# A change to a kernel

A Trainium2 kernel in raw Bass. Each change is traced through the code before it is run; then its result is given, and at the end why.

## The inputs

From the reference program:

~~~python
kernel_name = 'mk_gnn_resnorm_d2_gnn_r32_6c0a6a'
~~~

The reference program's inputs, by name, type and shape:

~~~text
x: float32 [3125, 128]
src: int32 [50000]
dst: int32 [50000]
edge_weight: float32 [50000]
L0_gnn_W_msg: float32 [128, 128]
L0_gnn_b_msg: float32 [128]
L0_gnn_W_ih: float32 [384, 128]
L0_gnn_W_hh: float32 [384, 128]
L0_gnn_b_ih: float32 [384]
L0_gnn_b_hh: float32 [384]
L1_gnn_We0: float32 [256, 128]
L1_gnn_be0: float32 [128]
L1_gnn_Wn0: float32 [256, 128]
L1_gnn_bn0: float32 [128]
L1_gnn_We1: float32 [384, 128]
L1_gnn_be1: float32 [128]
L1_gnn_Wn1: float32 [256, 128]
L1_gnn_bn1: float32 [128]
L1_gnn_We2: float32 [384, 128]
L1_gnn_be2: float32 [128]
L1_gnn_Wn2: float32 [256, 128]
L1_gnn_bn2: float32 [128]
~~~

## The kernel

This version passes the check below. Parts that the changes do not touch are left out, as marked.

~~~python
from contextlib import ExitStack
import concourse.bass as bass
from concourse import mybir
F32 = mybir.dt.float32
BF16 = mybir.dt.bfloat16
F16 = mybir.dt.float16
I32 = mybir.dt.int32
U32 = mybir.dt.uint32
ALU = mybir.AluOpType
ACT = mybir.ActivationFunctionType
AXIS_X = mybir.AxisListType.X
P = 128
NODES = 3125
EDGES = 50000
D = 128
GRU_STEPS = 5
EPS = 1e-5
WINDOWS = -(-NODES // P)
# ... lines 19 to 36 stand in the diff
    def on(self, ins):
        self.n += 1
        ins.then_inc(self.sem, 1)
        return self.base + self.n
def build(nc, x, xT, src, dst, edge_weight, W_msgT, b_msg, W_ihT, W_hhT, b_ih, b_hh,
          We0, be0, Wn0, bn0, We1, be1, Wn1, bn1, We2, be2, Wn2, bn2, out, debug=None):
    ctx = ExitStack()
    with ctx:
        psum = ctx.enter_context(nc.psum_tensor("psum", [P, 8, CHUNK], F32))
        def sb(name, shape, dt):
            return ctx.enter_context(nc.sbuf_tensor(name, shape, dt))
        keep = {
            "ident": sb("ident", [P, P], F32),
# ... lines 50 to 56 stand in the diff
        dst_rows = nc.dram_tensor("dst_rows", (STEPS * P,), BF16, kind="Internal").ap()
        tables = [nc.dram_tensor(f"{name}_table", (P, STEPS), dt, kind="Internal").ap()
                  for name, dt in (("src", I32), ("dst", F32), ("weight", F32))]
# ... lines 60 to 69 stand in the diff
                ("largest", [P, 3]))}
            step_tables(nc, src, dst, edge_weight, (xT, W_msgT, b_msg, W_ihT, W_hhT, b_ih, b_hh),
# ... lines 72 to 78 stand in the diff
            gated_steps(nc, psum, keep, hT, params, adj)
            if debug:
                debug("h5", nc, {"hT": hT})
        x1 = sb("x1", [P, WINDOWS, D], F32)
        add_and_norm(nc, "_0", x1, x, None, psum, keep, hT)
        if debug:
            debug("x1", nc, {"hT": hT})
        edge_layers(nc, ((We0, be0, Wn0, bn0), (We1, be1, Wn1, bn1), (We2, be2, Wn2, bn2)),
                    psum, keep, hT, dst_rows, tables, debug)
        add_and_norm(nc, "_1", x1, None, out, psum, keep, hT)
def clear_semaphores(nc):
    used = sorted(int(n) for n in nc.released_uncleared_semaphores)
    with nc.Block() as block:
        @block.sync
        def _(sp):
            start = 0
            for i in range(1, len(used) + 1):
                if i == len(used) or used[i] != used[i - 1] + 1:
                    sp.sem_clear(range(used[start], used[i - 1] + 1))
                    start = i
def step_tables(nc, src, dst, edge_weight, l0_inputs, psum, keep, hT, params, dst_rows, tables):
    xT, W_msgT, b_msg, W_ihT, W_hhT, b_ih, b_hh = l0_inputs
    with ExitStack() as ctx:
        def sb(name, shape, dt):
            return ctx.enter_context(nc.sbuf_tensor(name, shape, dt))
        def sem(name):
            return ctx.enter_context(nc.semaphore(name))
        W = WINDOWS
        whole = EDGES // P
        rest = EDGES - whole * P
        q_full = whole // P
        q_rows = whole - q_full * P
        raw = {n: sb(f"raw_{n}", [P, TCH, P], dt) for n, dt in
# ... lines 112 to 147 stand in the diff
        block = ctx.enter_context(nc.Block())
        @block.gpsimd
        def _(pool):
# ... lines 151 to 161 stand in the diff
            def after(ins):
# ... lines 163 to 296 stand in the diff
            for n, dram in (("dst", dst), ("src", src), ("weight", edge_weight)):
                full = dram[0:q_full * P * P].rearrange("(q r p) -> r q p", p=P, r=P)
                sp.dma_start(raw[n][:, 0:q_full, :], full).then_inc(edges_in[n], 16)
                part = dram[q_full * P * P:whole * P].rearrange("(r p) -> r p", p=P)
                sp.dma_start(raw[n][0:q_rows, q_full, :], part).then_inc(edges_in[n], 16)
                tail = dram[whole * P:EDGES].rearrange("(r p) -> r p", r=1)
                sp.dma_start(raw[n][q_rows:q_rows + 1, q_full, 0:rest], tail).then_inc(edges_in[n], 16)
            sp.dma_start(hT[:, 0:NODES], xT).then_inc(loads, 16)
            for name, dram in (("w_msg", W_msgT), ("w_ih", W_ihT), ("w_hh", W_hhT)):
                sp.dma_start(params[name][:], dram).then_inc(loads, 16)
            sp.dma_start(params["b_rep"][:], b_msg.rearrange("(a n) -> a n", a=1)
                         .broadcast_to([P, D])).then_inc(loads, 16)
# ... lines 309 to 311 left out
            sp.wait_ge(vec, done["tables"])
            for name, made in zip(tables, (src_e, dst_e, weight_e)):
                sp.dma_start(name, made[:]).then_inc(tables_out, 16)
            sp.wait_ge(vec, done["dst_t"])
            for q in range(TCH):
                n = min(P, STEPS - q * P)
                sp.dma_start(dst_rows[q * P * P:(q * P + n) * P].rearrange("(r p) -> r p", p=P),
                             dst_t[0:n, q, :]).then_inc(tables_out, 16)
            sp.wait_ge(tables_out, 16 * (TCH + 3))
            sp.wait_ge(loads, 7 * 16)
def build_adjacency(nc, psum, keep, adj):
    with ExitStack() as ctx:
        def sb(name, shape, dt):
# ... lines 325 to 426 stand in the diff
    return range(4 * g, min(4 * g + 4, WINDOWS))
def gated_steps(nc, psum, keep, hT, params, adj):
    with ExitStack() as ctx:
        def sb(name, shape, dt):
            return ctx.enter_context(nc.sbuf_tensor(name, shape, dt))
        def sem(name):
            return ctx.enter_context(nc.semaphore(name))
# ... lines 434 to 440 stand in the diff
        limits = sb("limits", [P, 3], F32)
        scales = sb("scales", [P, 2], F32)
        w_msg, w_ih, w_hh, b_rep, b_i, b_h = (
            params[k] for k in ("w_msg", "w_ih", "w_hh", "b_rep", "b_i", "b_h"))
        setup = sem("l0_setup")
        limit = sem("limit")
        messages = sem("messages")
        scaled = sem("scaled")
# ... lines 449 to 459 left out
        M_BANKS, AGG_BANK = (0, 1, 2), 3
        R_BANK, Z_BANK, IN_BANK, HN_BANK = 4, 5, 6, 7
        AHEAD = len(M_BANKS)
        EARLY = 5
        EXPONENT, TOP, TWICE = 0x7F800000, float((127 + 127 + 14) << 23), float((127 + 127) << 23)
        at = {}
        block = ctx.enter_context(nc.Block())
        @block.vector
        def _(dve):
            m = Marks(setup)
            def after(ins):
                dve.wait_ge(setup, m.on(ins))
            m.on(nc.vector.tensor_tensor(b_rz[:], b_i[:, 0:2], b_h[:, 0:2], ALU.add))
            dve.wait_ge(limit, 1)
            after(nc.vector.tensor_reduce(of_all[:], psum[0:3, R_BANK, 0:P], AXIS_X, ALU.max))
            at["spread3"] = m.on(nc.vector.tensor_scalar(spread3[:], keep["ident"][0:3, 0:3], of_all[:, 0:1],
                                                         None, ALU.mult))
            dve.wait_ge(limit, 2)
            after(nc.vector.tensor_copy(limits[:], psum[:, Z_BANK, 0:3]))
            after(nc.vector.tensor_scalar(limits[:, 0:1], limits[:, 0:1], 1.0, float(D), ALU.max, ALU.mult))
            after(nc.vector.scalar_tensor_tensor(out=limits[:, 0:1], in0=limits[:, 0:1],
                                                 scalar=limits[:, 1:2], in1=limits[:, 2:3],
                                                 op0=ALU.mult, op1=ALU.add))
            after(nc.vector.tensor_scalar(limits[:, 0:1], limits[:, 0:1], 1e-30, None, ALU.max))
            bits = scales[:].bitcast(I32)
            after(nc.vector.tensor_scalar(bits[:, 1:2], limits[:, 0:1].bitcast(I32), EXPONENT, None,
                                          ALU.bitwise_and))
            after(nc.vector.tensor_scalar(bits[:, 0:1], bits[:, 1:2], -1.0, TOP, ALU.mult, ALU.add))
# ... lines 488 to 490 left out
            dve.sem_inc(h_new, CHUNKS)
            def scale(s, g):
                k = len(group_tiles(g))
                dve.wait_ge(messages, s * CHUNKS + g + 1)
                nc.vector.scalar_tensor_tensor(
# ... lines 496 to 498 left out
                    op0=ALU.mult, op1=ALU.add).then_inc(scaled, 1)
            def split(s, g):
                k = len(group_tiles(g))
                dve.wait_ge(high, s * CHUNKS + g + 1)
                nc.vector.tensor_tensor(parts[:, 4 * g:4 * g + k, 1, :],
                                        scaled_m[:, g % 2, 0:k * P].rearrange("p (t d) -> p t d", d=P),
                                        parts[:, 4 * g:4 * g + k, 0, :], ALU.subtract).then_inc(low, 1)
# ... lines 506 to 515 left out
            def gate(at, cols, n_cols):
                h_c = hT[:, cols]
                first = at * 3 - 3
                dve.wait_ge(r_on, at)
                nc.vector.scalar_tensor_tensor(
                    out=n[:, 0:n_cols], in0=psum[:, HN_BANK, 0:n_cols], scalar=b_h[:, 2:3],
                    in1=r[:, 0:n_cols], op0=ALU.add, op1=ALU.mult).then_inc(inner, 1)
                dve.wait_ge(inner, first + 1)
                nc.vector.tensor_tensor(n[:, 0:n_cols], psum[:, IN_BANK, 0:n_cols], n[:, 0:n_cols],
                                        ALU.add).then_inc(n_pre, 1)
                dve.wait_ge(n_on, at)
                nc.vector.tensor_tensor(r[:, 0:n_cols], h_c, n[:, 0:n_cols],
                                        ALU.subtract).then_inc(inner, 1)
                dve.wait_ge(inner, first + 2)
                dve.wait_ge(z_on, at)
                nc.vector.tensor_tensor(r[:, 0:n_cols], r[:, 0:n_cols], z[:, 0:n_cols],
                                        ALU.mult).then_inc(inner, 1)
                dve.wait_ge(inner, first + 3)
                nc.vector.tensor_tensor(h_c, r[:, 0:n_cols], n[:, 0:n_cols],
                                        ALU.add).then_inc(h_new, 1)
                dve.wait_ge(h_new, at + CHUNKS)
# ... lines 537 to 553 left out
        def _(pe):
            def make_messages(s, g):
# ... lines 556 to 558 left out
                for i, t in enumerate(group_tiles(g)):
                    mm = nc.tensor.matmul(psum[:, M_BANKS[g % AHEAD], i * P:(i + 1) * P],
                                          hT[:, t * P:(t + 1) * P], w_msg[:], start=True, stop=True)
                mm.then_inc(messages, 1)
            def sum_over(cols, n_cols, windows):
                for w in windows:
                    for part in range(2):
                        mm = nc.tensor.matmul(psum[:, AGG_BANK, 0:n_cols], parts[:, w, part, :],
# ... lines 567 to 569 left out
            def sum_chunk(at, cols, n_cols):
                pe.wait_ge(agg_out, at - 1)
                sum_over(cols, n_cols, range(WINDOWS)).then_inc(summed, 1)
            def gate_products(at, slot, cols, n_cols):
                pe.wait_ge(h_new, at + CHUNKS - 1)
# ... lines 575 to 578 left out
                for bank, g, alone in ((R_BANK, 0, False), (Z_BANK, 1, False), (IN_BANK, 2, True)):
                    mm = nc.tensor.matmul(psum[:, bank, 0:n_cols], w_ih[:, g * D:(g + 1) * D],
# ... lines 581 to 584 left out
            nc.tensor.matmul(psum[:, Z_BANK, 0:3], keep["ones"][0:3, :], spread3[:],
                             start=True, stop=True).then_inc(limit, 1)
            def sum_groups(s, groups, to_make):
                for g in groups:
                    pe.wait_ge(low, s * CHUNKS + g + 1)
                    mm = sum_over(slice(0, CHUNK), CHUNK, group_tiles(g))
# ... lines 591 to 619 left out
        def _(act):
# ... lines 621 to 668 left out
def add_and_norm(nc, tag, v, base, result, psum, keep, hT):
    with ExitStack() as ctx:
        def sb(name, shape, dt):
            return ctx.enter_context(nc.sbuf_tensor(name + tag, shape, dt))
        def sem(name):
            return ctx.enter_context(nc.semaphore(name + tag))
        BATCHES = (range(0, 1), range(1, 3), range(3, 5), range(5, 7))
        stats = sb("stats", [P, WINDOWS, 6], F32)
        moments = sb("moments", [P, WINDOWS, 2], F32)
        spread = sb("spread", [P, WINDOWS], F32)
# ... lines 679 to 681 left out
        vec = sem("vec_n")
# ... lines 683 to 687 left out
        full = WINDOWS - 1
        at = {}
        def tiles(batch):
# ... lines 691 to 697 left out
        block = ctx.enter_context(nc.Block())
        @block.sync
        def _(sp):
            if base is not None:
                for b, batch in enumerate(BATCHES):
                    for to, dram in parts(base, batch):
                        if b == len(BATCHES) - 1:
                            sp.wait_ge(cleared, 1)
                        sp.dma_start(to, dram).then_inc(base_in[b], 16)
            if result is not None:
                n = 0
                for batch in BATCHES:
                    sp.wait_ge(scaled, tiles(batch)[-1] + 1)
                    for rows, dram in parts(result, batch):
                        sp.dma_start(dram, rows).then_inc(stored, 16)
                        n += 16
                sp.wait_ge(stored, n)
        @block.tensor
        def _(pe):
            for g in range(CHUNKS):
                for i, t in enumerate(group_tiles(g)):
                    mm = nc.tensor.transpose(psum[:, g, i * P:(i + 1) * P], hT[:, t * P:(t + 1) * P],
                                             keep["ident"][:])
                mm.then_inc(turned, 1)
            if result is None:
                for g in range(CHUNKS):
                    pe.wait_ge(scaled, group_tiles(g)[-1] + 1)
                    for i, t in enumerate(group_tiles(g)):
                        mm = nc.tensor.transpose(psum[:, g, i * P:(i + 1) * P], v[:, t, :],
                                                 keep["ident"][:])
                    mm.then_inc(back, 1)
        @block.vector
        def _(dve):
# ... lines 731 to 758 left out
        def _(act):
            nc.scalar.preload_act_table(ACT.Sqrt)
            for b, batch in enumerate(BATCHES):
                ts = slice(tiles(batch)[0], tiles(batch)[-1] + 1)
                act.wait_ge(vec, at[b])
                nc.scalar.activation(spread[:, ts], spread[:, ts], ACT.Sqrt).then_inc(rooted, 1)
            if result is None:
                for g in range(CHUNKS):
                    n = chunk_width(g)
                    act.wait_ge(back, g + 1)
                    nc.scalar.activation(hT[:, g * CHUNK:g * CHUNK + n], psum[:, g, 0:n],
                                         ACT.Copy).then_inc(back_out, 1)
def edge_layers(nc, weights, psum, keep, hT, dst_rows, tables, debug):
    with ExitStack() as ctx:
        def sb(name, shape, dt):
            return ctx.enter_context(nc.sbuf_tensor(name, shape, dt))
# ... lines 775 to 778 left out
            "weight": sb("weight", [P, STEPS], F32),
# ... lines 780 to 810 left out
def node_stage(nc, tag, update, products, psum, hT, t, p_dram, loads=(), tables=None,
               dst_rows=None):
    with ExitStack() as ctx:
        def sb(name, shape, dt):
            return ctx.enter_context(nc.sbuf_tensor(name + tag, shape, dt))
        def sem(name):
            return ctx.enter_context(nc.semaphore(name + tag))
# ... lines 818 to 829 left out
        pairs = [range(a, min(a + 2, WINDOWS)) for a in range(0, WINDOWS, 2)] if products else []
# ... lines 831 to 833 left out
        def bank(i, half):
            k = len(pairs[i])
            return psum[:, i % P_BANKS, 0:k * 2 * D].rearrange("p (k h d) -> p k h d", k=k, h=2)[:, :, half, :]
        block = ctx.enter_context(nc.Block())
        @block.sync
        def _(sp):
# ... lines 840 to 859 left out
        def _(pool):
            if products:
                if update:
                    pool.wait_ge(updated, CHUNKS)
                nc.gpsimd.memset(t["agg_t"][:], 0.0).then_inc(made, 1)
            if tables is not None:
                pool.wait_ge(tabs, 48)
        @block.tensor
        def _(pe):
# ... lines 869 to 882 left out
            for i, pair in enumerate(pairs):
# ... lines 884 to 888 left out
                for k, w in enumerate(pair):
                    mm = nc.tensor.matmul(psum[:, i % P_BANKS, k * 2 * D:(k + 1) * 2 * D],
# ... lines 891 to 895 left out
        def _(act):
# ... lines 897 to 920 left out
        def _(dve):
# ... lines 922 to 942 left out
def edge_pass(nc, tag, Wc, psum, keep, t, is_first, p_dram, e_before, e_after, next_loads):
    with ExitStack() as ctx:
        def sb(name, shape, dt):
            return ctx.enter_context(nc.sbuf_tensor(name + tag, shape, dt))
        def sem(name):
            return ctx.enter_context(nc.semaphore(name + tag))
        WIDE = QUAD * P
        ROWS, BEFORE, AFTER = 8, 4, 3
        AT_ONCE = 4
        w_c = sb("w_c", [P, D], F32)
        rows = sb("rows", [P, ROWS, WIDE], F32)
        before = sb("before", [P, BEFORE, WIDE], F32)
        after = sb("after", [P, AFTER, WIDE], F32)
# ... lines 956 to 963 left out
        spread = sem("spread")
# ... lines 965 to 978 left out
        block = ctx.enter_context(nc.Block())
        @block.gpsimd
        def _(pool):
            for q in range(QUADS):
                if q >= ROWS:
                    pool.wait_ge(summed, q - ROWS + 1)
                for m in range(QUAD):
                    s = q * QUAD + m
                    nc.gpsimd.indirect_dma_start(
                        out=rows[:, q % ROWS, m * D:(m + 1) * D], out_offset=None, in_=p_dram,
                        in_offset=bass.IndirectOffsetOnAxis(ap=t["src_i"][:, s:s + 1].bitcast(U32), axis=0),
                    ).then_inc(rows_in[q % ROWS], 16)
# ... lines 991 to 1061 left out
        def _(act):
            nc.scalar.preload_act_table(ACT.Relu)
            def relu(q):
                e = rows[:, q % ROWS, :]
                act.wait_ge(added, q + 1)
                nc.scalar.activation(e, e, ACT.Relu).then_inc(e_on, 1)
            def take(q):
                act.wait_ge(e_turned, q + 1)
                if q >= AFTER:
                    act.wait_ge(stored[q % AFTER], 16 * (q // AFTER))
                nc.scalar.activation(after[:, q % AFTER, :], psum[:, T_BANKS[q % len(T_BANKS)], 0:WIDE],
                                     ACT.Copy).then_inc(after_on, 1)
            for q in range(QUADS):
                relu(q)
                if e_after is not None and q >= 1:
                    take(q - 1)
            if e_after is not None:
                take(QUADS - 1)
# ... lines 1080 to 1085 left out
                nc.vector.tensor_scalar(hot, hot, keep["lane_f"][:, 0:1], None, ALU.is_equal
                                        ).then_inc(hot_t_on, 1)
            def weighted_hot(q, m):
                s = q * QUAD + m
                nc.vector.tensor_scalar(hot_w[:, q % 2, m, :], keep["col_f"][:], t["dst_loc"][:, s:s + 1],
                                        t["weight"][:, s:s + 1], ALU.is_equal, ALU.mult).then_inc(hot_on, 1)
# ... lines 1092 to 1134 left out
    laid = []
    for name in _INS:
        a = np.asarray(inputs[name])
        laid.append((name, np.ascontiguousarray(a.T if name in _TRANSPOSED else a)))
# ... lines 1139 to 1149 left out
~~~

## The check

Each version is built for the chip and then run in the instruction-level simulator with its race detector on. The run must end, and the outputs must be finite and agree with the reference within bounds. A version can fail by a data race, a semaphore race, a deadlock, NaN or inf, wrong values, a read of memory that it has not written, or a refusal by the build. The simulator fills memory that was never written with NaN and refuses most reads of bytes that still belong to an earlier tile. The race detector takes semaphore waits and drains, with what follows from them, as order. Queue order serves between TensorE's matmuls and transposes, except in the row-tile case below; on another engine it does not order a compute instruction's write after an earlier compute instruction's read, whatever the distance. It also counts as data races, when nothing orders them, two engines on one PSUM bank and 32-partition quadrant, reads included; two matmuls from different row tiles of one tiling mode into one bank and quadrant; and two Pool instructions in which different Q7 cores both read or both write the same 16 partitions, the cores being counted from each operand's start partition. A wait on an engine's compute instruction covers its earlier compute instructions. Most reads of SBUF or PSUM bytes last written under another tensor's name are refused, padding included.

## Change 1, to the kernel above

~~~diff
--- before.py
+++ after.py
@@ -19,18 +19,22 @@
 PADDED = WINDOWS * P
 LAST = NODES - (WINDOWS - 1) * P
 TILES = -(-EDGES // P)
-EVAC_DVE = (1, 3, 5)
 TCH = 4
-GROUP = 2
-MAX_PAIRS = -(-(EDGES // P + 4 * WINDOWS) // GROUP)
+SPANS = 8
+SPAN = -(-NODES // SPANS)
+BAND = P // SPANS
+BANDS = -(-NODES // BAND)
+BAND_STEPS = EDGES // P + BANDS
+HOT_BATCH = 8
+BAND_ROOM = -(-BAND_STEPS // HOT_BATCH) * HOT_BATCH
+SPAN_MUL, SPAN_SHIFT = 1341, 19
 QUAD = 4
 QUADS = -(-(EDGES // P + WINDOWS) // QUAD)
 STEPS = QUADS * QUAD
 HOT_CHUNKS = (0, 8, 32, 64, QUADS)
 CHUNK = 512
 CHUNKS = -(-NODES // CHUNK)
-CENTER = NODES // 2
-NO_NODE = 100000.0
+NO_NODE = 4095
 class Marks:
     def __init__(self, sem, base=0):
         self.sem, self.base, self.n = sem, base, 0
@@ -50,7 +54,6 @@
             "ones": sb("ones", [P, P], F32),
             "lane_f": sb("lane_f", [P, 1], F32),
             "col_f": sb("col_f", [P, P], F32),
-            "pairs_i": sb("pairs_i", [1, WINDOWS, 3], I32),
             "win_i": sb("win_i", [1, STEPS], I32),
         }
         hT = sb("hT", [P, PADDED], F32)
@@ -60,10 +63,12 @@
         with ExitStack() as l0:
             def l0_sb(name, shape, dt):
                 return l0.enter_context(nc.sbuf_tensor(name, shape, dt))
-            for name in ("src_c", "dst_c"):
-                keep[name] = l0_sb(name, [P, STEPS], F32)
-            keep["node_room"] = l0_sb("node_h", [P, 3 * CHUNK * 2 + P], F16)
-            keep["node_h"] = keep["node_room"][:, 0:PADDED]
+            keep["band_i"] = l0_sb("band_i", [1, BAND_ROOM], I32)
+            keep["band_end"] = l0_sb("band_end", [1, BANDS], I32)
+            room = keep["gate_room"] = l0_sb("gate_room", [P, 3 * CHUNK], F32)
+            keep["place_f"] = room[:, 0:BAND_ROOM]
+            keep["key_h"] = room[:, BAND_ROOM:2 * BAND_ROOM].bitcast(F16)[:, 0:BAND_ROOM]
+            keep["span_h"] = room[:, 2 * BAND_ROOM:3 * CHUNK].bitcast(F16)[:, 0:SPAN]
             params = {name: l0_sb(name, shape, F32) for name, shape in (
                 ("w_msg", [P, D]), ("w_ih", [P, 3 * D]), ("w_hh", [P, 3 * D]),
                 ("b_rep", [P, D]), ("b_i", [P, 3]), ("b_h", [P, 3]),
@@ -72,7 +77,7 @@
                         psum, keep, hT, params, dst_rows, tables)
             if debug:
                 debug("tables", nc, keep)
-            adj = l0_sb("adj", [P, WINDOWS, NODES], F16)
+            adj = l0_sb("adj", [P, WINDOWS, SPANS * SPAN], F16)
             build_adjacency(nc, psum, keep, adj)
             if debug:
                 debug("adj", nc, {"adj": adj})
@@ -112,36 +117,38 @@
                (("dst", I32), ("src", I32), ("weight", F32))}
         rows = {"dst": sb("rows_dst", [P, TCH, P], F32), "src": sb("rows_src", [P, TCH, P], F32),
                 "weight": raw["weight"]}
-        dst_h = sb("dst_h", [P, TCH * P], F16)
-        counts = sb("counts", [P, W + 1], F32)
-        step_f = sb("step_f", [P, STEPS], F32)
+        rows["key"] = sb("rows_key", [P, TCH, P], F32)
+        rows["place"] = sb("rows_place", [P, TCH, P], F32)
+        span_i = sb("span_i", [P, TCH, P], I32)
+        HALF = BANDS // 2
+        OTHERS = W - 1
+        step_f = sb("step_f", [P, BAND_ROOM], F32)
+        step_i = sb("step_i", [P, BAND_ROOM], I32)
         lane_i = sb("lane_i", [P, 1], I32)
-        tri = sb("tri", [P, P], F32)
-        edge_i = sb("edge_i", [W, 2], I32)
-        edge_f = sb("edge_f", [W, 2], F32)
-        size_f = sb("size_f", [W, 1], F32)
-        size_i = sb("size_i", [W, 1], I32)
-        size_g = sb("size_g", [W, 1], F32)
-        bounds = sb("bounds", [W, 5], F32)
+        lane_q = sb("lane_q", [P, TCH], F32)
+        band_start = sb("band_start", [P, BANDS], F32)
+        full_below = sb("full_below", [P, TCH, BANDS], F32)
+        first_step = sb("first_step", [P, 3], F32)
+        reached = sb("reached", [P, 2, BAND_ROOM], F32)
+        reached_w = sb("reached_w", [P, STEPS], F32)
+        band_of = sb("band_of", [P, BAND_ROOM], F32)
+        band_tile = sb("band_tile", [P, BAND_ROOM], F32)
+        win_of = sb("win_of", [P, STEPS], F32)
+        win_tile = sb("win_tile", [P, STEPS], F32)
+        pick = sb("pick", [P, TCH, BAND_ROOM], F32)
+        pick_w = sb("pick_w", [P, TCH, STEPS], F32)
         src_e = sb("src_e", [P, STEPS], I32)
         dst_e = sb("dst_e", [P, STEPS], F32)
         weight_e = sb("weight_e", [P, STEPS], F32)
-        flags = sb("flags", [W, 2, STEPS], F32)
-        names = sb("names", [W, P], F32)
-        tile_of = sb("tile_of", [P, STEPS], F32)
-        lane_q = sb("lane_q", [P, TCH], F32)
-        pick = sb("pick", [P, TCH, STEPS], F32)
-        below = pick[:].rearrange("p q s -> p (q s)")[:, 0:TCH * P].bitcast(F16)[:, 0:TCH * P]
-        step_i = pick[:, TCH - 1, :].bitcast(I32)
         dst_t = sb("dst_t", [P, TCH, P], BF16)
         edges_in = {n: sem(f"{n}_in") for n in raw}
         padded = sem("padded")
         iotas = sem("iotas")
         vec = sem("vec")
-        small = sem("small")
+        counted = sem("counted")
+        spread = sem("spread_t")
         picked = sem("picked")
         turned = sem("turned")
-        raw_turned = sem("raw_turned")
         loads = sem("l0_loads")
         tables_out = sem("tables_out")
         done = {}
@@ -151,11 +158,13 @@
             nc.gpsimd.memset(raw["dst"][:, TCH - 1, :], int(NO_NODE)).then_inc(padded, 1)
             nc.gpsimd.memset(raw["src"][:, TCH - 1, :], 0).then_inc(padded, 1)
             nc.gpsimd.memset(raw["weight"][:, TCH - 1, :], 0.0).then_inc(padded, 1)
-            nc.gpsimd.iota(step_i, [[1, STEPS]], 0, 0).then_inc(iotas, 1)
+            nc.gpsimd.iota(step_i[:], [[1, BAND_ROOM]], 0, 0).then_inc(iotas, 1)
             nc.gpsimd.iota(lane_i[:], [[0, 1]], 0, 1).then_inc(iotas, 1)
             nc.gpsimd.memset(keep["ones"][:], 1.0).then_inc(iotas, 1)
-            nc.gpsimd.iota(keep["node_h"], [[1, PADDED]], -CENTER, 0,
+            nc.gpsimd.iota(keep["span_h"], [[1, SPAN]], 0, 0,
                            allow_small_or_imprecise_dtypes=True).then_inc(iotas, 1)
+        def over_banks(bank, n):
+            return psum[:, bank:bank + 2, :].rearrange("p b c -> p (b c)")[:, 0:n]
         @block.vector
         def _(dve):
             v = Marks(vec)
@@ -163,134 +172,136 @@
                 dve.wait_ge(vec, v.on(ins))
             dve.wait_ge(iotas, 3)
             v.on(nc.vector.memset(dst_t[:, TCH - 1, :], 0.0))
-            v.on(nc.vector.tensor_copy(step_f[:], step_i))
+            v.on(nc.vector.tensor_copy(step_f[:], step_i[:]))
             v.on(nc.vector.tensor_copy(keep["lane_f"][:], lane_i[:]))
-            v.on(nc.vector.memset(counts[:, 0:1], 0.0))
             after(nc.vector.tensor_copy(keep["col_f"][:], step_i[:, 0:P]))
             v.on(nc.vector.tensor_scalar(keep["ident"][:], keep["col_f"][:], keep["lane_f"][:, 0:1],
                                          None, ALU.is_equal))
-            v.on(nc.vector.tensor_scalar(tri[:], keep["col_f"][:], keep["lane_f"][:, 0:1],
-                                         None, ALU.is_gt))
-            v.on(nc.vector.tensor_scalar(names[:], keep["ones"][0:W, :], keep["lane_f"][0:W, 0:1],
-                                         None, ALU.mult))
             for q in range(TCH):
                 v.on(nc.vector.tensor_scalar(lane_q[:, q:q + 1], keep["lane_f"][:], float(q * P), None,
                                              ALU.add))
+            v.on(nc.vector.tensor_scalar(band_start[:], step_f[:, 1:1 + BANDS], float(BAND), None, ALU.mult))
             dve.wait_ge(edges_in["dst"], 48)
-            after(nc.vector.tensor_scalar(dst_h[:], raw["dst"][:].rearrange("p q c -> p (q c)"),
-                                          -float(CENTER), 2000.0, ALU.add, ALU.min))
-            for w in range(1, W + 1):
-                after(nc.vector.tensor_scalar(below, dst_h[:], float(w * P - CENTER), 0.0, ALU.is_lt,
-                                              ALU.add, accum_out=counts[:, w:w + 1]))
-            done["counts"] = v.n
+            after(nc.vector.tensor_copy(rows["dst"][:], raw["dst"][:]))
+            for q in range(TCH):
+                v.on(nc.vector.tensor_scalar(full_below[:, q, :], band_start[:],
+                                             rows["dst"][:, q, P - 1:P], None, ALU.is_gt))
+            done["full"] = v.n
             dve.wait_ge(edges_in["src"], 48)
-            v.on(nc.vector.tensor_copy(rows["src"][:], raw["src"][:]))
-            v.on(nc.vector.tensor_copy(rows["dst"][:], raw["dst"][:]))
-            dve.wait_ge(small, 1)
-            after(nc.vector.tensor_copy(edge_i[:], psum[0:W, 0, 0:2]))
-            after(nc.vector.tensor_scalar(edge_i[:], edge_i[:], P.bit_length() - 1, None,
-                                          ALU.logical_shift_right))
-            after(nc.vector.tensor_copy(edge_f[:], edge_i[:]))
-            after(nc.vector.tensor_tensor(size_f[:], edge_f[:, 1:2], edge_f[:, 0:1], ALU.subtract))
-            after(nc.vector.tensor_scalar(size_i[:], size_f[:], float(GROUP), float(2 * GROUP),
-                                          ALU.add, ALU.max))
-            after(nc.vector.tensor_scalar(size_i[:], size_i[:], GROUP.bit_length() - 1, None,
-                                          ALU.logical_shift_right))
-            v.on(nc.vector.tensor_copy(size_g[:], size_i[:]))
-            done["sizes"] = v.n
-            after(nc.vector.tensor_scalar(bounds[:, 0:2], edge_f[:], keep["lane_f"][0:W, 0:1], None, ALU.add))
-            after(nc.vector.tensor_scalar(bounds[:, 1:2], bounds[:, 1:2], 1.0, None, ALU.add))
-            v.on(nc.vector.tensor_scalar(flags[:, 0, :], step_f[0:W, :], bounds[:, 0:1], None, ALU.is_ge))
-            after(nc.vector.tensor_scalar(flags[:, 1, :], step_f[0:W, :], bounds[:, 1:2], None,
-                                          ALU.is_lt))
-            after(nc.vector.tensor_tensor(flags[:, 1, :], flags[:, 1, :], flags[:, 0, :], ALU.mult))
-            done["flags"] = v.n
-            dve.wait_ge(small, 2)
-            v.on(nc.vector.tensor_copy(bounds[:, 2:3], psum[0:W, 1, 0:1]))
-            v.on(nc.vector.tensor_tensor(bounds[:, 3:4], psum[0:W, 1, 0:1], size_g[:], ALU.add))
-            v.on(nc.vector.scalar_tensor_tensor(out=bounds[:, 4:5], in0=psum[0:W, 1, 0:1],
-                                                scalar=float(GROUP), in1=edge_f[:, 0:1],
-                                                op0=ALU.mult, op1=ALU.subtract))
-            done["pairs"] = v.n
-            dve.wait_ge(small, 3)
-            v.on(nc.vector.tensor_copy(keep["win_i"][:], psum[0:1, 3, 0:STEPS]))
-            after(nc.vector.scalar_tensor_tensor(out=tile_of[:], in0=psum[:, 3, 0:STEPS], scalar=-1.0,
+            after(nc.vector.tensor_scalar(span_i[:], raw["src"][:], float(SPAN_MUL), None, ALU.mult))
+            after(nc.vector.tensor_scalar(span_i[:], span_i[:], SPAN_SHIFT, None, ALU.logical_shift_right))
+            v.on(nc.vector.scalar_tensor_tensor(out=rows["place"][:], in0=span_i[:], scalar=-float(SPAN),
+                                                in1=raw["src"][:], op0=ALU.mult, op1=ALU.add))
+            v.on(nc.vector.scalar_tensor_tensor(out=rows["key"][:], in0=raw["dst"][:], scalar=float(SPANS),
+                                                in1=span_i[:], op0=ALU.mult, op1=ALU.add))
+            dve.wait_ge(counted, 1)
+            for i, n in ((0, HALF), (1, HALF), (2, OTHERS)):
+                v.on(nc.vector.tensor_scalar(first_step[0:n, i:i + 1], psum[0:n, 0, i:i + 1],
+                                             keep["lane_f"][0:n, 0:1], 1.0 + (HALF if i == 1 else 0),
+                                             ALU.add, ALU.add))
+            dve.wait_ge(vec, v.n)
+            for i in range(2):
+                v.on(nc.vector.tensor_scalar(reached[0:HALF, i, :], step_f[0:HALF, :],
+                                             first_step[0:HALF, i:i + 1], None, ALU.is_ge))
+            done["reached"] = v.n
+            v.on(nc.vector.tensor_scalar(reached_w[0:OTHERS, :], step_f[0:OTHERS, 0:STEPS],
+                                         first_step[0:OTHERS, 2:3], None, ALU.is_ge))
+            done["reached_w"] = v.n
+            v.on(nc.vector.tensor_tensor(keep["band_end"][:], psum[0:1, 0, 4:4 + BANDS],
+                                         step_f[0:1, 1:1 + BANDS], ALU.add))
+            dve.wait_ge(spread, 1)
+            after(nc.vector.scalar_tensor_tensor(out=band_tile[:], in0=over_banks(1, BAND_ROOM), scalar=-1.0,
                                                  in1=step_f[:], op0=ALU.mult, op1=ALU.add))
             for q in range(TCH):
-                v.on(nc.vector.tensor_scalar(pick[:, q, :], tile_of[:], lane_q[:, q:q + 1], None,
+                v.on(nc.vector.tensor_scalar(pick[:, q, :], band_tile[:], lane_q[:, q:q + 1], None,
                                              ALU.is_equal))
             done["pick"] = v.n
-            dve.wait_ge(vec, v.n)
-            after(nc.vector.tensor_copy(tile_of[:], psum[:, 3, 0:STEPS]))
-            dve.wait_ge(small, 4)
-            for i in range(3):
-                v.on(nc.vector.tensor_copy(keep["pairs_i"][:, :, i], psum[0:1, 2, i * W:(i + 1) * W]))
+            v.on(nc.vector.tensor_copy(band_of[:], over_banks(1, BAND_ROOM)))
+            v.on(nc.vector.tensor_scalar(keep["band_i"][:], over_banks(1, BAND_ROOM)[0:1, :], 1.0, None,
+                                         ALU.add))
+            dve.wait_ge(spread, 2)
+            after(nc.vector.scalar_tensor_tensor(out=win_tile[:], in0=psum[:, 3, 0:STEPS], scalar=-1.0,
+                                                 in1=step_f[:, 0:STEPS], op0=ALU.mult, op1=ALU.add))
+            for q in range(TCH):
+                v.on(nc.vector.tensor_scalar(pick_w[:, q, :], win_tile[:], lane_q[:, q:q + 1], None,
+                                             ALU.is_equal))
+            done["pick_w"] = v.n
+            v.on(nc.vector.tensor_copy(win_of[:], psum[:, 3, 0:STEPS]))
+            v.on(nc.vector.tensor_copy(keep["win_i"][:], psum[0:1, 3, 0:STEPS]))
+            v.on(nc.vector.tensor_copy(rows["src"][:], raw["src"][:]))
+            done["rows"] = v.n
+            dve.wait_ge(picked, 1)
+            v.on(nc.vector.scalar_tensor_tensor(out=keep["key_h"], in0=band_of[:], scalar=-float(P),
+                                                in1=over_banks(4, BAND_ROOM), op0=ALU.mult, op1=ALU.add))
+            done["key"] = v.n
+            dve.wait_ge(picked, 2)
+            v.on(nc.vector.tensor_copy(keep["place_f"][:, 0:BAND_STEPS], over_banks(6, BAND_STEPS)))
+            done["place"] = v.n
             dve.wait_ge(loads, 7 * 16)
             v.on(nc.vector.memset(hT[:, NODES:PADDED], 0.0))
             for i, of in enumerate((hT[:, 0:NODES], params["w_msg"][:], params["b_rep"][:])):
                 v.on(nc.vector.tensor_reduce(params["largest"][:, i:i + 1], of, AXIS_X, ALU.max,
                                              apply_absolute_value=True))
-            dve.wait_ge(picked, 1)
+            dve.wait_ge(picked, 3)
             after(nc.vector.scalar_tensor_tensor(
-                out=dst_e[:], in0=tile_of[:], scalar=-float(P), in1=psum[:, 5, 0:STEPS],
+                out=dst_e[:], in0=win_of[:], scalar=-float(P), in1=psum[:, 4, 0:STEPS],
                 op0=ALU.mult, op1=ALU.add))
             done["dst_e"] = v.n
-            dve.wait_ge(picked, 2)
-            v.on(nc.vector.tensor_copy(src_e[:], psum[:, 6, 0:STEPS]))
-            dve.wait_ge(picked, 3)
-            v.on(nc.vector.tensor_copy(weight_e[:], psum[:, 7, 0:STEPS]))
+            dve.wait_ge(picked, 4)
+            v.on(nc.vector.tensor_copy(src_e[:], psum[:, 5, 0:STEPS]))
+            dve.wait_ge(picked, 5)
+            v.on(nc.vector.tensor_copy(weight_e[:], psum[:, 6, 0:STEPS]))
             done["tables"] = v.n
             for q in range(TCH):
                 n_q = min(P, STEPS - q * P)
                 dve.wait_ge(turned, q + 1)
                 v.on(nc.vector.tensor_copy(dst_t[0:n_q, q, :], psum[0:n_q, q, 0:P]))
             done["dst_t"] = v.n
-            for i, name in enumerate(("src_c", "dst_c")):
-                dve.wait_ge(raw_turned, i + 1)
-                v.on(nc.vector.tensor_scalar(keep[name][:], psum[:, 4 - 4 * i, 0:STEPS], -float(CENTER), None,
-                                             ALU.add))
         @block.tensor
         def _(pe):
             ones = keep["ones"]
-            pe.wait_ge(vec, done["counts"])
+            def over_tiles(out, lhsT, rhs):
+                for q in range(TCH):
+                    mm = nc.tensor.matmul(out, lhsT(q), rhs(q), start=(q == 0), stop=(q == TCH - 1))
+                return mm
+            pe.wait_ge(vec, done["full"])
             pe.wait_ge(iotas, 3)
-            nc.tensor.matmul(psum[0:W, 0, 0:1], counts[:, 0:W], ones[:, 0:1], start=True, stop=True)
-            nc.tensor.matmul(psum[0:W, 0, 1:2], counts[:, 1:W + 1], ones[:, 0:1],
-                             start=True, stop=True).then_inc(small, 1)
-            pe.wait_ge(vec, done["sizes"])
-            nc.tensor.matmul(psum[0:W, 1, 0:1], tri[0:W, 0:W], size_g[:],
-                             start=True, stop=True).then_inc(small, 1)
-            pe.wait_ge(vec, done["flags"])
-            nc.tensor.matmul(psum[:, 3, 0:STEPS], names[:], flags[:, 1, :],
-                             start=True, stop=True).then_inc(small, 1)
-            pe.wait_ge(vec, done["pairs"])
-            for i in range(3):
-                mm = nc.tensor.matmul(psum[0:1, 2, i * W:(i + 1) * W], bounds[:, 2 + i:3 + i],
-                                      keep["ident"][0:W, 0:W], start=True, stop=True)
-            mm.then_inc(small, 1)
-            for q in range(TCH):
-                n = min(P, STEPS - q * P)
-                mm = nc.tensor.transpose(psum[:, 4, q * P:q * P + n], rows["src"][0:n, q, :],
-                                         keep["ident"][0:n, 0:n])
-            mm.then_inc(raw_turned, 1)
+            for i in range(2):
+                over_tiles(psum[0:HALF, 0, i:i + 1], lambda q: full_below[:, q, i * HALF:(i + 1) * HALF],
+                           lambda q: ones[:, 0:1])
+            over_tiles(psum[0:OTHERS, 0, 2:3], lambda q: full_below[:, q, SPANS - 1:BANDS - 1:SPANS],
+                       lambda q: ones[:, 0:1])
+            over_tiles(psum[0:1, 0, 4:4 + BANDS], lambda q: ones[:, 0:1],
+                       lambda q: full_below[:, q, :]).then_inc(counted, 1)
+            pe.wait_ge(vec, done["reached"])
+            for b, (a, n) in enumerate(((0, CHUNK), (CHUNK, BAND_ROOM - CHUNK))):
+                for i in range(2):
+                    mm = nc.tensor.matmul(psum[:, 1 + b, 0:n], ones[0:HALF, :], reached[0:HALF, i, a:a + n],
+                                          start=(i == 0), stop=(i == 1))
+            mm.then_inc(spread, 1)
+            pe.wait_ge(vec, done["reached_w"])
+            nc.tensor.matmul(psum[:, 3, 0:STEPS], ones[0:OTHERS, :], reached_w[0:OTHERS, :],
+                             start=True, stop=True).then_inc(spread, 1)
             pe.wait_ge(vec, done["pick"])
+            for bank, name in ((4, "key"), (6, "place")):
+                for b, (a, n) in enumerate(((0, CHUNK), (CHUNK, BAND_ROOM - CHUNK))):
+                    mm = over_tiles(psum[:, bank + b, 0:n], lambda q: rows[name][:, q, :],
+                                    lambda q: pick[:, q, a:a + n])
+                mm.then_inc(picked, 1)
+            pe.wait_ge(vec, done["rows"])
             pe.wait_ge(edges_in["weight"], 48)
-            for b, name in ((5, "dst"), (6, "src"), (7, "weight")):
-                for q in range(TCH):
-                    mm = nc.tensor.matmul(psum[:, b, 0:STEPS], rows[name][:, q, :], pick[:, q, :],
-                                          start=(q == 0), stop=(q == TCH - 1))
-                mm.then_inc(picked, 1)
+            for bank, name in ((4, "dst"), (5, "src"), (6, "weight")):
+                if bank == 4:
+                    pe.wait_ge(vec, done["key"])
+                if bank == 6:
+                    pe.wait_ge(vec, done["place"])
+                over_tiles(psum[:, bank, 0:STEPS], lambda q: rows[name][:, q, :],
+                           lambda q: pick_w[:, q, :]).then_inc(picked, 1)
             pe.wait_ge(vec, done["dst_e"])
             for q in range(TCH):
                 n = min(P, STEPS - q * P)
                 nc.tensor.transpose(psum[0:n, q, 0:P], dst_e[:, q * P:q * P + n],
                                     keep["ident"][:]).then_inc(turned, 1)
-            pe.wait_ge(vec, done["dst_t"])
-            for q in range(TCH):
-                n = min(P, STEPS - q * P)
-                mm = nc.tensor.transpose(psum[:, 0, q * P:q * P + n], rows["dst"][0:n, q, :],
-                                         keep["ident"][0:n, 0:n])
-            mm.then_inc(raw_turned, 1)
         @block.sync
         def _(sp):
             sp.wait_ge(padded, 3)
@@ -325,102 +336,89 @@
             return ctx.enter_context(nc.sbuf_tensor(name, shape, dt))
         def sem(name):
             return ctx.enter_context(nc.semaphore(name))
-        node_h, src_c, dst_c = keep["node_h"], keep["src_c"], keep["dst_c"]
-        src_hot = sb("src_hot", [P, 2, NODES], F16)
-        dst_hot = sb("dst_hot", [P, 2, P], F16)
-        HALF = CHUNKS // 2 * CHUNK
-        hot = sem("hot")
-        half_used = sem("half_used")
-        used = sem("used")
-        act_out = sem("act_out")
-        dve_out = sem("dve_out")
-        def width(c):
-            return min(CHUNK, NODES - c * CHUNK)
-        act_banks = [c for c in range(CHUNKS) if c not in EVAC_DVE]
+        MOVES, BATCHES, STAGES, BANKS, AT_ONCE = 8, 2, 4, 8, 14
+        span_h, key_h, place_f = keep["span_h"], keep["key_h"], keep["place_f"]
+        src_hot = sb("src_hot", [P, MOVES, SPAN], F16)
+        dst_hot = sb("dst_hot", [P, BATCHES, HOT_BATCH, P], F16)
+        stage = sb("stage", [P, STAGES, SPAN], F16)
+        zeros = sb("zeros", [P, SPAN], F32)
+        zeroed = sem("zeroed")
+        src_on = sem("src_on")
+        dst_on = sem("dst_on")
+        counted = sem("counted_a")
+        free = sem("bank_free")
+        staged = sem("staged")
+        laid = [sem(f"laid{i}") for i in range(STAGES)]
         block = ctx.enter_context(nc.Block())
-        def window_pairs(w, engine):
-            _, (first, end) = nc.values_load_multi_w_load_instructions(
-                keep["pairs_i"][0:1, w if isinstance(w, int) else bass.ds(w, 1), 0:2],
-                engines=(engine,), min_val=0, max_val=MAX_PAIRS)
-            return first, end
-        def pairs_and_tiles(w):
-            first, end = window_pairs(w, mybir.EngineType.DVE)
-            skipped = nc.values_load(keep["pairs_i"][0:1, w if isinstance(w, int) else bass.ds(w, 1), 2:3],
-                                     engines=(mybir.EngineType.DVE,), min_val=0, max_val=GROUP * MAX_PAIRS)
-            return first, end, skipped
+        @block.gpsimd
+        def _(pool):
+            nc.gpsimd.memset(zeros[:], 0.0).then_inc(zeroed, 1)
+            pool.wait_ge(zeroed, 1)
+            last = (BANDS - 1) % SPANS * BAND + BAND
+            nc.gpsimd.memset(adj[last:P, WINDOWS - 1, :], 0.0).then_inc(zeroed, 1)
         @block.vector
         def _(dve):
-            dve.sem_inc(half_used, 2)
-            dve.sem_inc(used, 2)
-            def one_hots(pair, skipped, w):
-                tile = nc.s_assert_within(
-                    pair * GROUP - skipped, 0, STEPS - GROUP,
-                    skip_runtime_bounds_check_because="a window reads at most three tiles past its last")
-                for j in range(2):
-                    k = bass.ds(tile + j, 1)
-                    dve.wait_ge(half_used, pair * 2 + j + 1)
-                    nc.vector.tensor_scalar(src_hot[:, j, 0:HALF], node_h[:, 0:HALF], src_c[:, k],
-                                            None, ALU.is_equal).then_inc(hot, 1)
-                    dve.wait_ge(used, pair * 2 + j + 1)
-                    nc.vector.tensor_scalar(dst_hot[:, j, :], node_h[:, w * P:(w + 1) * P] if isinstance(w, int)
-                                            else node_h[:, bass.ds(w * P, P)], dst_c[:, k], None,
-                                            ALU.is_equal).then_inc(hot, 1)
-                    nc.vector.tensor_scalar(src_hot[:, j, HALF:NODES], node_h[:, HALF:NODES],
-                                            src_c[:, k], None, ALU.is_equal).then_inc(hot, 1)
-            def rest_of(first, end, skipped, w):
-                with dve.Fori(first + 1, end) as pair:
-                    one_hots(pair, skipped, w)
-            def take(w, end):
-                dve.wait_ge(used, end * 2 + 2)
-                for c in EVAC_DVE:
-                    nc.vector.tensor_copy(adj[:, w, c * CHUNK:c * CHUNK + width(c)],
-                                          psum[:, c, 0:width(c)]).then_inc(dve_out, 1)
-            first, _, skipped = pairs_and_tiles(0)
-            one_hots(first, skipped, 0)
-            with dve.Fori(0, WINDOWS - 1) as w:
-                first, end, skipped = pairs_and_tiles(w)
-                rest_of(first, end, skipped, w)
-                first, _, skipped = pairs_and_tiles(w + 1)
-                one_hots(first, skipped, w + 1)
-                take(bass.ds(w, 1), end)
-            first, end, skipped = pairs_and_tiles(WINDOWS - 1)
-            rest_of(first, end, skipped, WINDOWS - 1)
-            take(WINDOWS - 1, end)
+            for s in range(BAND_STEPS):
+                if s % HOT_BATCH == 0:
+                    b = s // HOT_BATCH
+                    if b >= BATCHES:
+                        dve.wait_ge(counted, (b - BATCHES + 1) * HOT_BATCH)
+                    nc.vector.tensor_tensor(
+                        dst_hot[:, b % BATCHES, :, :],
+                        span_h[:, 0:P].unsqueeze(1).broadcast_to([P, HOT_BATCH, P]),
+                        key_h[:, s:s + HOT_BATCH].unsqueeze(2).broadcast_to([P, HOT_BATCH, P]),
+                        ALU.is_equal).then_inc(dst_on, 1)
+                if s >= MOVES:
+                    dve.wait_ge(counted, s - MOVES + 1)
+                nc.vector.tensor_scalar(src_hot[:, s % MOVES, :], span_h, place_f[:, s:s + 1], None,
+                                        ALU.is_equal).then_inc(src_on, 1)
+        @block.tensor
+        def _(pe):
+            for s in range(BAND_STEPS):
+                if s % AT_ONCE == 0:
+                    n = min(AT_ONCE, BAND_STEPS - s)
+                    _, values = nc.values_load_multi_w_load_instructions(
+                        keep["band_i"][0:1, s:s + n], engines=(mybir.EngineType.PE,),
+                        min_val=1, max_val=BANDS,
+                        skip_runtime_bounds_check_because="a band's number is a sum over the bands after the first")
+                nth = values[s % AT_ONCE]
+                bank = nc.s_assert_within(nth & (BANKS - 1), 0, BANKS - 1,
+                                          skip_runtime_bounds_check_because="three bits of the band's number")
+                pe.wait_ge(dst_on, s // HOT_BATCH + 1)
+                pe.wait_ge(src_on, s + 1)
+                pe.wait_ge(free, nth & 255)
+                nc.tensor.matmul(psum[:, bass.ds(bank, 1), 0:SPAN],
+                                 dst_hot[:, s // HOT_BATCH % BATCHES, s % HOT_BATCH, :],
+                                 src_hot[:, s % MOVES, :], start=False, stop=False,
+                                 skip_group_check=True).then_inc(counted, 1)
         @block.scalar
         def _(act):
             nc.scalar.preload_act_table(ACT.Copy)
-            with act.Fori(0, WINDOWS) as w:
-                _, end = window_pairs(w, mybir.EngineType.Activation)
-                act.wait_ge(used, end * 2 + 2)
-                for c in act_banks:
-                    nc.scalar.copy(adj[:, bass.ds(w, 1), c * CHUNK:c * CHUNK + width(c)],
-                                   psum[:, c, 0:width(c)]).then_inc(act_out, 1)
-        @block.tensor
-        def _(pe):
-            pe.sem_inc(act_out, len(act_banks))
-            pe.sem_inc(dve_out, len(EVAC_DVE))
-            def multiply(pair, w=None):
-                for j in range(2):
-                    pe.wait_ge(hot, pair * 6 + 3 * j + 2)
-                    for c in range(CHUNKS):
-                        if c * CHUNK == HALF:
-                            pe.wait_ge(hot, pair * 6 + 3 * j + 3)
-                        start = w is not None and j == 0
-                        if start and c in EVAC_DVE:
-                            pe.wait_ge(dve_out, w * len(EVAC_DVE) + EVAC_DVE.index(c) + 1)
-                        elif start:
-                            pe.wait_ge(act_out, w * len(act_banks) + act_banks.index(c) + 1)
-                        mm = nc.tensor.matmul(psum[:, c, 0:width(c)], dst_hot[:, j, :],
-                                              src_hot[:, j, c * CHUNK:c * CHUNK + width(c)],
-                                              start=start, stop=False, skip_group_check=True)
-                        if (c + 1) * CHUNK == HALF:
-                            mm.then_inc(half_used, 1)
-                    mm.then_inc(used, 1)
-            with pe.Fori(0, WINDOWS) as w:
-                first, end = window_pairs(w, mybir.EngineType.PE)
-                multiply(first, w)
-                with pe.Fori(first + 1, end) as pair:
-                    multiply(pair)
+            act.wait_ge(zeroed, 1)
+            for b in range(BANKS):
+                nc.scalar.copy(psum[:, (b + 1) % BANKS, 0:SPAN], zeros[:]).then_inc(free, 1)
+            for g in range(BANDS):
+                if g % AT_ONCE == 0:
+                    _, ends = nc.values_load_multi_w_load_instructions(
+                        keep["band_end"][0:1, g:g + AT_ONCE], engines=(mybir.EngineType.Activation,),
+                        min_val=1, max_val=BAND_STEPS)
+                act.wait_ge(counted, ends[g % AT_ONCE])
+                if g >= STAGES:
+                    act.wait_ge(laid[g % STAGES], 16 * (g // STAGES))
+                nc.scalar.copy(stage[:, g % STAGES, :], psum[:, (g + 1) % BANKS, 0:SPAN]).then_inc(staged, 1)
+                if g + BANKS < BANDS:
+                    act.wait_ge(staged, g + 1)
+                    nc.scalar.copy(psum[:, (g + 1) % BANKS, 0:SPAN], zeros[:]).then_inc(free, 1)
+        @block.sync
+        def _(sp):
+            for g in range(BANDS):
+                a = g % SPANS * BAND
+                sp.wait_ge(staged, g + 1)
+                sp.dma_start(adj[a:a + BAND, g // SPANS, :].rearrange("d (a b) -> d a b", a=SPANS),
+                             stage[:, g % STAGES, :]).then_inc(laid[g % STAGES], 16)
+            for i in range(STAGES):
+                sp.wait_ge(laid[i], 16 * len(range(i, BANDS, STAGES)))
+            sp.wait_ge(zeroed, 2)
 def chunk_width(c):
     return min(CHUNK, NODES - c * CHUNK)
 def group_tiles(g):
@@ -434,7 +432,7 @@
         parts = sb("parts", [P, WINDOWS, 2, P], F16)
         scaled_m = sb("scaled_m", [P, 2, CHUNK], F32)
         agg = sb("agg", [P, 2, CHUNK], F32)
-        r, z, n = (keep["node_room"][:].bitcast(F32)[:, i * CHUNK:(i + 1) * CHUNK] for i in range(3))
+        r, z, n = (keep["gate_room"][:, i * CHUNK:(i + 1) * CHUNK] for i in range(3))
         b_rz = sb("b_rz", [P, 2], F32)
         of_all = sb("of_all", [3, 1], F32)
         spread3 = sb("spread3", [3, 3], F32)
~~~

### Trace

1. The diff, in order.
   - Constants: SPANS=8, SPAN=391, BAND=16, BANDS=196, BAND_STEPS=390+196=586, BAND_ROOM=592, NO_NODE=4095. STEPS stays 416.
   - `keep`: `pairs_i`, `src_c`, `dst_c` and `node_room` go. `band_i`, `band_end` and `gate_room` come, the last with three views.
   - `adj` widens from 3125 to 3128 columns.
   - `step_tables`: new tiles, semaphores `counted`, `spread_t`, `picked` up to 5, new use of PSUM banks 0 to 7.
   - `build_adjacency`: static loops over 586 steps, eight PSUM banks used as a ring, ACT zeroing, a four-slot `stage`, SBUF-to-SBUF DMAs.
   - `gated_steps`: `r, z, n` come from `gate_room`.

2. Views of `gate_room`, 1536 fp32. `place_f` is 0:592. `key_h` is 592:1184 seen as fp16, first 592. `span_h` is 1184:1536, which is 704 fp16, first 391. They are disjoint and fit.

3. Space. Persistent before: 6400+3328+300+156250 = 166278 bytes. Now: 6144+2368+784+156400 = 165696. The gated phase shrinks. In the adjacency phase the scratch is 6256+4096+3128+1564 = 15044. With hT 12800, about 4.1 KB of params and small tiles, the total is near 201000 against about 208 KiB. It fits.

4. Is `span_i` exactly src // 391? 391*1341=524331 ≥ 524288 and 390*1341=522990 is below. 2737*1341=3670317 ≥ 7*524288=3670016 and 2736*1341=3668976 is below. The largest product, 3124*1341=4189284, is under 2^24, so VectorE's fp32 arithmetic is exact, as the Trainium skill's VectorE page says. The shift works on integers. Exact.

5. Step numbering. `band_start[j]` = (j+1)*16. `full_below` is 1 where a tile's last dst lies below it. The column sum is the number of whole tiles before band j+1. `first_step` adds lane+1 (or +99 for the second half), so band b starts at tiles+b. Band 0 runs through the tile where band 1 starts, and the shared tile is repeated. For j=195 the start is 3136. Tiles 0..389 are below, while tile 390 has padding 4095 in its last lane, so the sum is 390 and `band_end[195]` = 390+196 = 586 = BAND_STEPS. Step 585 has band 195 and tile 390. Steps 586..591 get band 196, tiles 390..395, whose rows exist in chunk 3.

6. Windows. The slice 7:195:8 gives 7..191, 24 entries = OTHERS. Entry i belongs to window i+1 and adds i+1. Step 415 gets window 24, tile 391, dst 4095-3072=1023, which matches no lane. src and weight are 0 there.

7. Does fp16 in `key_h` make a false match? Key is dst*8+span-128*band. True entries lie in 0..127. Neighbours are exact up to 2048, and larger ones cannot round into 0..127. Padding gives 32760-24960=7800 at the least, and 32760 is below the fp16 maximum. No false match.

8. Order on VectorE in the tables. `step_f` and `lane_f` precede `after(...col_f)`. `band_start` is covered by `after(...rows["dst"])`. `span_i` uses `after` twice before both readers. `first_step` is followed by `dve.wait_ge(vec, v.n)`. `band_of` is covered by `after(...win_tile)`. `win_of` is read for `dst_e` after `picked` 3, which lies behind `done["rows"]`. All reads have a wait.

9. PSUM in the tables. Bank 0 takes four groups one after another, each with `start=(q == 0)`; a later start clears bits, not data, by the PSUM page of the Trainium skill, so the finished columns survive. Banks 1 and 2 hold 512+80 columns and `over_banks(1, 592)` reads precisely those. Keys go to banks 4 and 5, places to 6 and 7. Reuse: bank 4 waits `done["key"]`, which covers the read of 5 as well; bank 6 waits `done["place"]`. Transposes into banks 0..3 wait `done["dst_e"]`, after every VectorE read of those banks. No two engines share a bank unordered.

10. Adjacency, operand rings. `dst_hot`: batch 2 waits `counted` ≥ 8, which ends batch 0; batch 73 waits 576, the end of batch 71. It reads `key_h[584:592]`, all written. `src_hot`: step 8 waits 1, step 585 waits 578 = step 577 done, the slot's previous user. `place_f` is written to 586 and read to 585. TensorE waits `dst_on` ≥ s//8+1 and `src_on` ≥ s+1. The rings close.

11. Bank ring. Band g has nth=g+1 and bank (g+1)%8. ACT's first eight zeroings give `free`=1..8, in that bank order. After reading band g, ACT zeroes for band g+8 and raises `free` to g+9, which is that band's nth. `nth & 255` leaves 1..196 unchanged. ACT reads band g only at `counted` ≥ `ends`, for g=195 at 586. Between its read and its zero write stands `act.wait_ge(staged, g + 1)`. Every semaphore of the ring (`free`, `counted`, `staged`) is raised by one engine's compute instructions, so no wait on them has two meanings.

12. Could `start=False` add to stale data or lose a sum? A bit that is set adds to ACT's zeros; a clear bit overwrites and is set for the next step. The PSUM page of the Trainium skill names 0 as the seed that is safe either way. Each matmul covers all 128 partitions and the same 391 columns. Leftover NaN is overwritten by the zero copies. Sums are right in both bit states.

13. Deadlock? VectorE waits only on `counted`, TensorE on VectorE and on `free`, ACT on Pool's `zeroed`, older counts and DMAs issued from sync, sync on `staged` and at its end on `laid` and `zeroed`. Band 8 needs only ACT's work on band 0. Each band has at least one step, even if empty, so nothing circles.

14. Stage and store. g=4 waits `laid[0]` ≥ 16, the completion of DMA 0. Source partition d*8+a maps to row d and column a*391+b. The destination is [16, 8, 391], partitions in dim 0 and later dims within the row; the source is [128, 391], with equal element counts in the same order. The final waits are 16*49 on each slot. Whether the builder objects to the unequal ranks is not settled by the printed lines or by the Trainium skill, so it stays a small risk.

15. Coverage of `adj`. Windows 0..23 get all eight bands. Window 24 gets bands 192..195, rows 0..63, and the Pool memset writes rows 64..127 (`last`=3*16+16=64). The regions are disjoint and everything is written. `zeros` is waited for before the second memset and by ACT.

16. Register loads. 586 is 41 groups of 14 and one of 12; 196 is 14 groups of 14. Slices stay inside, values stay in 1..196 and 1..586. The dynamic bank output has an extra unit dimension, harmless in element count.

17. Weighing. The riskiest new access is the accumulation with `start=False` into recycled banks, closed by `pe.wait_ge(free, nth & 255)` and the zero copy behind `act.wait_ge(staged, g + 1)`. What remains is builder acceptance of the reshaped DMA, register use and dynamic bank. No fault was found, so the forecast is a pass.

Verdict before the run: it passes the check (chance of passing: 83 in 100).

### Result

The version passed the check. It also gave the right result on a Trainium2 chip.

## Why change 1 passed

A near version failed with a data race:

~~~text
RaceCondition: Serialization hazard (Pool instruction with Q7 core 4 writing SBUF partitions 64-79 then Pool instruction with Q7 core 0 writing SBUF partitions 64-79): the earlier instruction is Pool instruction #13 and engine Pool is only synchronized with Pool instructions through #12 when the current instruction issues; two Q7 cores both reading, or both writing, the same 16 SBUF partitions at the same time can corrupt data and hang the Pool engine (seen on trn2 hardware). Make the Pool engine wait for the earlier instruction's completion before it issues the current one.
Earlier instruction:
[cut]
~~~

From that version to this one (the hunks that bear on the fault; 5 others are left out):

~~~diff
--- before.py
+++ after.py
@@ -358,4 +354,5 @@
         def _(pool):
             nc.gpsimd.memset(zeros[:], 0.0).then_inc(zeroed, 1)
+            pool.wait_ge(zeroed, 1)
             last = (BANDS - 1) % SPANS * BAND + BAND
             nc.gpsimd.memset(adj[last:P, WINDOWS - 1, :], 0.0).then_inc(zeroed, 1)
~~~

The easiest place to break is the pair of Pool memsets in `build_adjacency`. `zeros[:]` starts at partition 0, so Q7 core 4 writes partitions 64-79. `last` is (195 % 8)·16+16 = 64, so `adj[last:P, WINDOWS - 1, :]` starts at 64 and core 0 writes partitions 64-79 there. The buffers share no byte, but two cores write the same 16 partitions, and Pool's queue order does not hold core 0 back until core 4 is done.

The near version lacked `pool.wait_ge(zeroed, 1)` between the two memsets. Its message names exactly this: "Q7 core 4 writing SBUF partitions 64-79 then Pool instruction with Q7 core 0 writing SBUF partitions 64-79". The passing version waits for the first memset's own increment before the second issues.

The deciding rule comes from the check's statement and the message, which also says the hazard was seen on trn2 hardware. The GPSIMD page supports its base: consecutive Pool instructions are no barrier between the cores.

The PSUM ring holds through `pe.wait_ge(free, nth & 255)` and through `act.wait_ge(staged, g + 1)` before each later zero copy. A version with only the latter removed was not run.

The trace in hindsight. The forecast was right. Steps 10 to 12 closed the operand rings and the recycled banks. Step 15 came nearest to the near version's fault: it noted that "`zeros` is waited for before the second memset" and that the regions are disjoint, yet never counted Q7 cores, so the wait's purpose was missed, and step 17 ranked another access as riskiest. Step 7 is false at "7800 at the least": steps 586..591 have band 196, so the padding key there is 32760-25088 = 7672. No matmul uses those steps, and 7672 matches no lane either. The pass settles the doubts in steps 14 and 17 about builder acceptance of the reshaped DMA and the dynamic bank. No step rested on left-out lines.

To carry over. When a change adds two Pool compute instructions whose operands start at different partitions, map the Q7 cores from each start and look for a completion wait between them wherever two cores write, or both read, the same 16 partitions, even if the buffers are separate.
